# A change to a kernel

A Trainium2 kernel in raw Bass. Each change is traced through the code before it is run; then its result is given, and at the end why.

## The inputs

From the reference program:

~~~python
kernel_name = 'mk_xattn_ffn_d1_seqx_r8_9f8753'
~~~

The reference program's inputs, by name, type and shape:

~~~text
x: float32 [8, 256, 128]
ctx_512: float32 [8, 1601, 64]
L0_xattn_Wq: float32 [128, 128]
L0_xattn_bq: float32 [128]
L0_xattn_Wk: float32 [64, 128]
L0_xattn_bk: float32 [128]
L0_xattn_Wv: float32 [64, 128]
L0_xattn_bv: float32 [128]
L0_ffn_norm_weight: float32 [128]
L0_ffn_router_w: float32 [8, 128]
L0_ffn_sw1: float32 [128, 512]
L0_ffn_sb1: float32 [512]
L0_ffn_sw2: float32 [512, 128]
L0_ffn_sb2: float32 [128]
L0_ffn_ew1: float32 [8, 128, 512]
L0_ffn_eb1: float32 [8, 512]
L0_ffn_ew2: float32 [8, 512, 128]
L0_ffn_eb2: float32 [8, 128]
~~~

## The kernel

This version passes the check below. Parts that the changes do not touch are left out, as marked.

~~~python
from contextlib import ExitStack
import concourse.bass as bass
from concourse import mybir
F32 = mybir.dt.float32
F32R = mybir.dt.float32r
ALU = mybir.AluOpType
ACT = mybir.ActivationFunctionType
AX = mybir.AxisListType.X
P = 128
def wait(eng, sem, value):
    if not (isinstance(value, int) and value <= 0):
        eng.wait_ge(sem, value)
class Chain:
    def __init__(self, eng, sem):
        self.eng, self.sem, self.base, self.n = eng, sem, 0, 0
    def step(self, ins):
        ins.then_inc(self.sem, 1)
        self.n += 1
        self.eng.wait_ge(self.sem, self.base + self.n)
    def enter(self, i, per_round):
        self.first, self.per_round = self.n, per_round
        self.base = (i - 1) * per_round
    def leave(self, rounds):
        assert self.n == self.first + self.per_round, (self.n - self.first, self.per_round)
        self.base, self.n = 0, self.first + rounds * self.per_round
def xattn_moe_kernel(nc, x, ctx, Wq, bq, Wk, bk, Wv, bv, nw, router_w, sw1, sb1, sw2, sb2,
                     ew1, eb1, ew2, eb2, out):
    B, LQ, D = x.shape
    NK, KD = ctx.shape[1:]
    E, _, H = ew1.shape
    T = B * LQ
    NT = T // P
    HB = H // P
    KT = NK // P
    TAIL = NK - KT * P
    TAILE = TAIL + TAIL % 2
    NKT = KT + 1
# ... lines 38 to 47 stand in the diff
    NG = len(GROUPS)
    def tile_rows(j):
# ... lines 50 to 56 stand in the diff
        def sem(name):
            return st.enter_context(nc.semaphore(name))
# ... lines 59 to 69 stand in the diff
        ph1 = ExitStack()
        craw = [sb(f"craw{u}", [P, NKT, KD], F32, ph1) for u in range(2)]
        cnat = sb("cnat", [P, NKT, 2 * KD], F32R, ph1)
        cT = [sb(f"cT{u}", [P, KT * P + TAILE], F32R, ph1) for u in range(2)]
        probs = [sb(f"probs{s}", [P, NK + NK % 2], F32, ph1) for s in range(2)]
# ... lines 75 to 80 stand in the diff
        qh = [sb(f"qh{u}", [P, LQ], F32R, ph1) for u in range(2)]
        ql = [sb(f"ql{u}", [P, LQ], F32R, ph1) for u in range(2)]
        oT = sb("oT", [KD, LQ], F32, ph1)
        st6 = sb("st6", [P, NT, 6], F32, ph1)
# ... lines 85 to 97 left out
        rows = sb("rows", [NCOL, P], F32, ph1)
# ... lines 99 to 103 left out
        wqT = sb("wqT", [P, D], F32, ph1)
        wk2T = sb("wk2T", [P, 2 * KD + 1], F32, ph1)
        wqk = sb("wqk", [P, 2 * KD + 1], F32, ph1)
        rwT = sb("rwT", [P, E], F32, ph1)
# ... lines 108 to 132 stand in the diff
        PV = ps[0:KD, 6, 0:LQ]
        MI = ps[:, 7, :]
        x_in0, x_in1, setup_in = sem("x_in0"), sem("x_in1"), sem("setup_in")
        ctx_in = [sem("ctx_in0"), sem("ctx_in1")]
        cpv_in = [sem("cpv_in0"), sem("cpv_in1")]
        w_in = [sem("w_in0"), sem("w_in1")]
        consts = sem("consts")
        setT, setT_out = sem("setT"), sem("setT_out")
        setM, setM_out = sem("setM"), sem("setM_out")
        c_hi, w_hi = sem("c_hi"), sem("w_hi")
        c_split = sem("c_split")
        w_split = sem("w_split")
        pool_chain, dve_chain = sem("pool_chain"), sem("dve_chain")
        stats1, stats2_out = sem("stats1"), sem("stats2_out")
        ln1, ln2 = sem("ln1"), sem("ln2")
        cT_full, cT_out = sem("cT_full"), sem("cT_out")
        xnT_full, xnT_out = sem("xnT_full"), sem("xnT_out")
        q_full, qh_out, q_out = sem("q_full"), sem("qh_out"), sem("q_out")
        s_done = sem("s_done")
        bias_done = sem("bias_done")
        exp_done = sem("exp_done")
        pt_full = sem("pt_full")
        pt0_out, pt1_out = sem("pt0_out"), sem("pt1_out")
        pv_done, oT_out = sem("pv_done"), sem("oT_out")
        o_done, x1_out = sem("o_done"), sem("x1_out")
# ... lines 158 to 171 stand in the diff
            def load_keys(dst, b, done):
                nc.sync.dma_start(dst[:, 0:KT, :], ctx[b, 0:KT * P, :].rearrange("(p j) d -> p j d", j=KT)).then_inc(done, 16)
                nc.sync.dma_start(dst[0:TAIL, KT, :], ctx[b, KT * P:NK, :]).then_inc(done, 16)
            def load_weights(w1, w2, u):
                nc.sync.dma_start(wraw[u][:, 0:H], w1).then_inc(w_in[u], 16)
                nc.sync.dma_start(wraw[u][:, H:2 * H].rearrange("p (j o) -> p j o", j=HB),
                                  w2.rearrange("(j p) o -> p j o", p=P)).then_inc(w_in[u], 16)
# ... lines 179 to 193 stand in the diff
            load_weights(sw1, sw2, 0)
# ... lines 195 to 204 stand in the diff
                if not (isinstance(b, int) and (b == 0 or b == B - 1)):
                    wait(sp, pv_done, b)
# ... lines 207 to 209 left out
            with sp.Fori(1, PAIRS - 1) as i:
                batch(2 * i, 0, False)
# ... lines 212 to 233 stand in the diff
            gp.affine_select(out=ident[:], in_=ident[:], compare_op=ALU.not_equal, fill=1.0, base=0,
                             pattern=[[-1, P]], channel_multiplier=1).then_inc(consts, 1)
            gp.memset(eps1[:], 1e-5)
            gp.memset(eps2[:], 1e-8)
            ch.step(gp.memset(mhalf[:], -0.5))
            def split_ctx(b, k):
                pool.wait_ge(c_hi, b + 1)
                gp.tensor_tensor(cnat[:, :, KD:2 * KD], craw[k][:], cnat[:, :, 0:KD].bitcast(F32),
                                 ALU.subtract).then_inc(c_split, 1)
            def split_weights(n, e, u):
                pool.wait_ge(w_hi, n + 1)
                gp.tensor_tensor(Wl[:, e, :], wraw[u][:], Wh[:, e, :].bitcast(F32), ALU.subtract).then_inc(w_split, 1)
            def norm1(b):
                wait(pool, xnT_full, b)
                t = bass.ts(b, 2)
                ch.step(gp.tensor_tensor(xn[:], xa[:, t, :], mv1[:, t, 0:1].broadcast_to([P, 2, D]), ALU.subtract))
                gp.tensor_tensor(xn[:], xn[:], rstd1[:, 1, t].unsqueeze(2).broadcast_to([P, 2, D]),
                                 ALU.mult).then_inc(ln1, 1)
                gp.tensor_tensor(xa[:, t, :], xa[:, t, :],
                                 bvB[:].unsqueeze(1).broadcast_to([P, 2, D]), ALU.add).then_inc(xb_out, 1)
# ... lines 254 to 259 stand in the diff
                ch.step(gp.tensor_tensor(lnt[:, 3, :], lnt[:, 2, :], mhalf[:, 0:2], ALU.pow))
                ch.step(gp.tensor_tensor(lnt[:, 4, :], mv2[:, :, 1], lnt[:, 3, :], ALU.mult))
                ch.step(gp.tensor_tensor(lnt[:, 5, :], lnt[:, 4, :], lnt[:, 3, :], ALU.mult))
                ch.step(gp.tensor_tensor(lnt[:, 6, :], lnt[:, 5, :], eps2[:], ALU.add))
                ch.step(gp.tensor_tensor(lnt[:, 7, :], lnt[:, 6, :], mhalf[:, 0:2], ALU.pow))
                ch.step(gp.tensor_tensor(lnt[:, 0, :], lnt[:, 7, :], lnt[:, 3, :], ALU.mult))
                gp.tensor_tensor(yn[:], yn[:], lnt[:, 0, :].unsqueeze(2).broadcast_to([P, 2, D]),
                                 ALU.mult).then_inc(ln2, 1)
            split_ctx(0, 0)
# ... lines 269 to 275 stand in the diff
            def cycle(b, k):
                if not (isinstance(b, int) and b >= B - 2):
                    norm1(b + 2)
                if not (isinstance(b, int) and b < 2):
                    norm2(b - 2)
                split_weights(b, E if isinstance(b, int) and b == 0 else b - 1, k)
                if not (isinstance(b, int) and b >= B - 2):
                    split_ctx(b + 2, k)
            cycle(0, 0)
            cycle(1, 1)
            with pool.Fori(1, PAIRS - 1) as i:
                ch.enter(i, 2 * (1 + 7))
                cycle(2 * i, 0)
                cycle(2 * i + 1, 1)
            ch.leave(PAIRS - 2)
            cycle(B - 2, 0)
            cycle(B - 1, 1)
# ... lines 293 to 318 stand in the diff
            act.wait_ge(setT, 4)
            a.copy(wqT[:], ps[:, 0, 0:D]).then_inc(setT_out, 1)
            a.copy(cols[:], ps[:, 2, 0:NCOL]).then_inc(setT_out, 1)
            a.copy(rwT[:], ps[:, 3, 0:E]).then_inc(setT_out, 1)
            act.wait_ge(setM, 3)
            a.copy(wqk[:], ps[:, 0, 0:2 * KD + 1]).then_inc(setM_out, 1)
            def ctx_groups(b, k, gs):
                for g in gs:
# ... lines 327 to 329 left out
                    a.copy(cT[k][:, j0 * P:j0 * P + w], PT[g % 2][:, 0:w]).then_inc(cT_out, 1)
            def queriesT(b):
                act.wait_ge(xnT_full, b + 1)
                a.copy(xnT[:], MI[:, 0:LQ]).then_inc(xnT_out, 1)
            def queries(b, k):
                act.wait_ge(q_full, b + 1)
                a.activation(qh[k][:], MI[:, 0:LQ], ACT.Identity, bias=bqk[:, 0:1]).then_inc(qh_out, 1)
            def ctx_hi(b, k):
                wait(act, ctx_in[k], (b + (2 - k)) * 16)
                wait(act, cT_full, NG * b)
                a.copy(cnat[:, :, 0:KD], craw[k][:]).then_inc(c_hi, 1)
            def weights_hi(n, e, u):
                wait(act, w_in[u], (n + (2 - u)) * 16)
                a.copy(Wh[:, e, :], wraw[u][:]).then_inc(w_hi, 1)
# ... lines 344 to 371 left out
            def cycle(b, k):
                first = isinstance(b, int) and b == 0
                last = isinstance(b, int) and b == B - 1
                more = not (isinstance(b, int) and b >= B - 2)
                if not last:
                    ctx_groups(b + 1, 1 - k, (0, 1))
                exps(2 * b + 1, k, 1)
                if more:
                    queriesT(b + 2)
                if not last:
                    ctx_groups(b + 1, 1 - k, (2, 3))
                weights_hi(b, E if first else b - 1, k)
                if more:
                    queries(b + 2, k)
                prob_groups(b, k, (0, 1))
                if not last:
                    exps(2 * b + 2, 1 - k, 0)
                if more:
                    ctx_hi(b + 2, k)
                prob_groups(b, k, (2, 3))
                if not first:
                    attn_out(b - 1)
                if not (isinstance(b, int) and b < 2):
                    normedT(b - 2)
            cycle(0, 0)
            cycle(1, 1)
            with act.Fori(1, PAIRS - 1) as i:
                cycle(2 * i, 0)
                cycle(2 * i + 1, 1)
            cycle(B - 2, 0)
            cycle(B - 1, 1)
            weights_hi(B, B - 1, 0)
# ... lines 404 to 410 stand in the diff
                wait(act, split_out, n - 1)
                a.activation(rl[n % 2][:], ps[:, j, :], ACT.Relu, bias=bias).then_inc(relu_out, 1)
            def shared(c):
# ... lines 414 to 423 stand in the diff
                    shared(n // HB - 1)
                if n == YT_AT:
                    normedT(B - 1)
                if n == LOGITS_AT:
# ... lines 428 to 449 stand in the diff
            tr(ps[:, 3, 0:E], rw_s[:], ident[0:E, 0:E]).then_inc(setT, 1)
            pe.wait_ge(setT_out, 6)
            mm(ps[:, 0, 0:2 * KD + 1], wqT[:], wk2T[:], start=True, stop=True).then_inc(setM, 1)
            mm(ps[:, 1, 0:1], wk2T[:, 0:2 * KD], cols[:, BQ:BQ + 1], start=True, stop=True).then_inc(setM, 1)
            mm(ps[:, 2, 0:1], bqrep[:], cols[:, BK:BK + 1], start=True, stop=True).then_inc(setM, 1)
            def ctx_groups(b, gs):
                for g in gs:
# ... lines 457 to 459 left out
                    if isinstance(b, int) and (b == 0 or b == 1 and g < 2):
                        wait(pe, cT_out, NG * b + g - 1)
# ... lines 462 to 470 left out
            def queriesT(b):
                pe.wait_ge(ln1, b + 1)
                wait(pe, x1_out, b - 3)
                wait(pe, q_out, b)
# ... lines 475 to 557 left out
            def cycle(b, k):
                first = isinstance(b, int) and b == 0
# ... lines 560 to 599 left out
            LAG = 3
            def up(n, e, j, xs):
                wait(pe, relu_out, n - 3)
                w = slice(j * P, (j + 1) * P)
                mm(ps[:, j, :], Wh[:, e, w], xTh[:, xs], start=True, stop=False)
                mm(ps[:, j, :], Wh[:, e, w], xTl[:, xs], start=False, stop=False)
                mm(ps[:, j, :], Wl[:, e, w], xTh[:, xs], start=False, stop=True).then_inc(up_done, 1)
            def down(n, e, j, y):
                pe.wait_ge(split_out, n + 1)
                w = slice(H + j * P, H + (j + 1) * P)
                mm(ps[:, y, :], Wh[:, e, w], hh[j][:], start=(j == 0), stop=False)
                mm(ps[:, y, :], Wl[:, e, w], hh[j][:], start=False, stop=False)
                last = mm(ps[:, y, :], Wh[:, e, w], hl[j][:], start=False, stop=(j == HB - 1))
                last.then_inc(down_done, 1)
            def down_shared(n):
                c = n // HB
# ... lines 616 to 644 stand in the diff
                if n >= LAG:
                    down_shared(n - LAG)
                if n == PROJECT_AT:
                    project(B - 1)
                if n == YT_AT:
# ... lines 650 to 676 stand in the diff
            ch = Chain(dve, dve_chain)
            def stats2(b):
# ... lines 679 to 695 left out
            v.tensor_copy(wk2T[:, KD:2 * KD], ps[:, 1, 0:KD]).then_inc(setT_out, 1)
            dve.wait_ge(setT_out, 4)
            v.tensor_copy(wk2T[:, 2 * KD:2 * KD + 1], cols[:, BK:BK + 1]).then_inc(setT_out, 1)
            v.tensor_copy(bqrep[:], cols[:, BQ:BQ + 1].broadcast_to([P, P])).then_inc(setT_out, 1)
# ... lines 700 to 748 left out
            def cycle(b, k):
                later = not (isinstance(b, int) and b < 2)
                if later:
                    x1(b - 2)
                if not (isinstance(b, int) and b == 0):
                    row_sums(b - 1, 1 - k)
                if later:
                    ch.step(stats2(b - 2))
                    wait(dve, ln2, b - 2)
                prob_groups(b, k, (0,))
                if later:
                    moments2()
                prob_groups(b, k, (1, 2, 3))
                if not (isinstance(b, int) and b == B - 1):
                    row_max(2 * b + 2, 1 - k, 0)
                if not (isinstance(b, int) and b >= B - 2):
                    queries(b + 2, k)
                if not (isinstance(b, int) and b == B - 1):
                    row_max(2 * b + 3, 1 - k, 1)
                if later:
                    normedT(b - 2)
# ... lines 770 to 779 left out
            def last_x1(b):
# ... lines 781 to 784 left out
                dve.wait_ge(ln2, b)
                moments2()
            def split_shared(n):
# ... lines 788 to 810 stand in the diff
                split_shared(n)
            last_x1(B - 1)
            for n in range(3, YT_AT):
# ... lines 814 to 817 left out
            dve.wait_ge(nexp, 1)
            ch.step(v.tensor_scalar(pr[:], pr[:], 1.0, None, ALU.add))
            ch.step(v.reciprocal(pr[:], pr[:]))
            v.tensor_tensor(rk[0][:], pr[:].unsqueeze(2).broadcast_to([P, NT, E, E]),
                            pr[:].unsqueeze(3).broadcast_to([P, NT, E, E]), ALU.is_equal).then_inc(equal_out, 1)
# ... lines 823 to 825 left out
            for n in range(LOGITS_AT + 1, TIES_AT):
                split_shared(n)
            dve.wait_ge(ties_out, 1)
# ... lines 829 to 864 stand in the diff
_OUTS = [((8, 256, 128), 'float32')]
def kernel(**inputs):
# ... lines 867 to 883 left out
~~~

## The check

Each version is built for the chip and then run in the instruction-level simulator with its race detector on. The run must end, and the outputs must be finite and agree with the reference within bounds. A version can fail by a data race, a semaphore race, a deadlock, NaN or inf, wrong values, a read of memory that it has not written, or a refusal by the build. The simulator fills memory that was never written with NaN and refuses most reads of bytes that still belong to an earlier tile.

## Change 1, to the kernel above

~~~diff
--- before.py
+++ after.py
@@ -38,10 +38,12 @@
     NE = E + 1
     CH = 512
     NC = T // CH
-    BLK = NE * HB
     SH = NC * HB
-    RB = E * HB
-    NCOL = BLK + 4 + E
+    TOPK = 2
+    KJ = TOPK * NT
+    SLT = TOPK * T // P + E - 1
+    SLW = SLT + SLT % 2
+    NCOL = HB + 4
     PAIRS = B // 2
     assert D == P and LQ == 2 * P and 2 * KD == P and T % CH == 0 and B % 2 == 0
     GROUPS = [(a, min(a + 4, NKT)) for a in range(0, NKT, 4)]
@@ -50,7 +52,8 @@
         return P if j < KT else TAIL
     xt = x.rearrange("b (s p) d -> p (b s) d", p=P)
     ot = out.rearrange("b (s p) d -> p (b s) d", p=P)
-    comb_d = nc.dram_tensor("comb_scratch", (E, T), F32, kind="Internal").ap()
+    yn_d = nc.dram_tensor("normed_scratch", (T + 1, D), F32, kind="Internal").ap()
+    eo_d = nc.dram_tensor("expert_out_scratch", (TOPK * T + SLT * P, D), F32, kind="Internal").ap()
     with ExitStack() as st:
         def sb(name, shape, dt=F32, ctx_=None):
             return (ctx_ or st).enter_context(nc.sbuf_tensor(name, shape, dt))
@@ -59,11 +62,11 @@
         xa = sb("xa", [P, NT, D])
         xTh = sb("xTh", [P, T], F32R)
         xTl = sb("xTl", [P, T], F32R)
-        Wh = sb("Wh", [P, NE, 2 * H], F32R)
-        Wl = sb("Wl", [P, NE, 2 * H], F32R)
+        W = sb("W", [P, 2, NE, 2 * H], F32R)
+        Wh, Wl = W[:, 0], W[:, 1]
         ident = sb("ident", [P, P])
         cols = sb("cols", [P, NCOL])
-        B1, BQ, BK, NW, SB2, EB2 = 0, BLK, BLK + 1, BLK + 2, BLK + 3, BLK + 4
+        B1, BQ, BK, NW, SB2 = 0, HB, HB + 1, HB + 2, HB + 3
         sharedT = sb("sharedT", [P, T])
         rwTh = sb("rwTh", [P, E], F32R)
         rwTl = sb("rwTl", [P, E], F32R)
@@ -75,6 +78,7 @@
         cpv = [sb(f"cpv{u}", [P, NKT, KD], F32, ph1) for u in range(2)]
         pT = [sb(f"pT{u}", [P, NKT, LQ], F32, ph1) for u in range(2)]
         wraw = [sb(f"wraw{u}", [P, 2 * H], F32, ph1) for u in range(2)]
+        zrow = sb("zrow", [1, D], F32, ph1)
         xn = sb("xn", [P, 2, D], F32, ph1)
         yn = sb("yn", [P, 2, D], F32, ph1)
         xnT = sb("xnT", [P, LQ], F32, ph1)
@@ -108,25 +112,54 @@
         bqk = sb("bqk", [P, 2], F32, ph1)
         bqrep = sb("bqrep", [P, P], F32, ph1)
         ph1.close()
-        comb = sb("comb", [P, NT, E])
         pr = sb("pr", [P, NT, E])
         rank = sb("rank", [P, NT, E])
-        den = sb("den", [P, NT])
         lowi = sb("lowi", [P, E, E])
+        low128 = sb("low128", [P, E, E])
         rl = [sb(f"rl{i}", [P, CH]) for i in range(2)]
         hh = [sb(f"hh{j}", [P, CH], F32R) for j in range(HB)]
         hl = [sb(f"hl{j}", [P, CH], F32R) for j in range(HB)]
+        rk = [sb(f"rk{i}", [P, NT, E, E]) for i in range(2)]
+        both = sb("both", [P, NT, E], F32R)
+        first = sb("first", [P, NT, E])
+        msum = [sb("msum", [P, E]), sb("msumR", [P, E], F32R)]
+        cw = [sb(f"cw{i}", [P, NT, E]) for i in range(3)]
+        wts = sb("wts", [P, TOPK, NT])
+        den = sb("den", [P, NT])
+        cmp16 = sb("cmp16", [P, E, NT])
+        cmpE = sb("cmpE", [P, E, E])
+        ntile = sb("ntile", [P, E])
+        off = sb("off", [P, 2, E])
+        slot = sb("slot", [P, TOPK, NT])
+        sloti = sb("sloti", [P, 2, TOPK, NT], mybir.dt.int32)
+        slo = sb("slo", [P, TOPK, NT])
+        shi = sb("shi", [P, TOPK, NT])
+        inv = [sb(f"inv{i}", [P, SLW]) for i in range(5)]
+        cmpT = sb("cmpT", [1, SLT, E])
+        texp = sb("texp", [1, SLT])
+        upper = [sb("upper", [P, P]), sb("upperR", [P, P], F32R)]
+        ones = [sb("ones", [P, P]), sb("onesR", [P, P], F32R)]
+        io1 = sb("io1", [P, P])
+        io128 = sb("io128", [P, SLW])
+        iden = sb("iden", [P, KJ])
+        junk = sb("junk", [P, SLW])
+        ixg = sb("ixg", [P, SLW], mybir.dt.uint32)
+        ixs = sb("ixs", [P, SLW], mybir.dt.uint32)
+        expert_of = sb("expert_of", [1, SLT], mybir.dt.int32)
+        row_in = [sb(f"row_in{i}", [P, 1], mybir.dt.uint32) for i in range(2)]
+        row_out = [sb(f"row_out{i}", [P, 1], mybir.dt.uint32) for i in range(2)]
+        xg = [sb(f"xg{i}", [P, D]) for i in range(2)]
+        txh = [sb(f"txh{i}", [P, P], F32R) for i in range(2)]
+        txl = [sb(f"txl{i}", [P, P], F32R) for i in range(2)]
+        ysb = [sb(f"ysb{i}", [P, D]) for i in range(2)]
+        b1B = sb("b1B", [P, E, H])
+        b2B = sb("b2B", [P, E, D])
         ph2 = ExitStack()
-        rk = [sb(f"rk{i}", [P, NT, E, E], F32, ph2) for i in range(2)]
+        hot_lo = sb("hot_lo", [P, KJ, P], F32R, ph2)
+        hot = sb("hot", [P, KJ, SLW], F32, ph2)
+        hot_id = sb("hot_id", [P, KJ, SLW], F32R, ph2)
         ph2.close()
-        ph3 = ExitStack()
-        combT = sb("combT", [E, T], F32, ph3)
-        ph3.close()
-        tmp = [sb(f"tmp{i}", [P, CH]) for i in range(2)]
-        fin = sb("fin", [P, CH])
-        outs = sb("outs", [P, CH // P, D])
-        acc = sb("acc", [P, CH])
-        cb = sb("cb", [P, E, T])
+        eo = sb("eo", [P, TOPK, NT, D])
         ps = st.enter_context(nc.psum_tensor("ps", [P, 8, 512], F32))
         S = ps[:, 0:4, :].rearrange("p a b -> p (a b)")
         PT = [ps[:, 4, :], ps[:, 5, :]]
@@ -158,14 +191,30 @@
         yT_full, yTh_out, yT_out = sem("yT_full"), sem("yTh_out"), sem("yT_out")
         lg_full = sem("lg_full")
         xb_out, bqk_out, rinv_out = sem("xb_out"), sem("bqk_out"), sem("rinv_out")
-        nexp, comb_done, combT_full, combT_out = sem("nexp"), sem("comb_done"), sem("combT_full"), sem("combT_out")
-        comb_st, cb_in0, cb_in1 = sem("comb_st"), sem("cb_in0"), sem("cb_in1")
+        nexp, sel_out, pos_full, slots_out = sem("nexp"), sem("sel_out"), sem("pos_full"), sem("slots_out")
+        inv_full, tables = sem("inv_full"), sem("tables")
         equal_out, ties_out = sem("equal_out"), sem("ties_out")
-        up_done, relu_out, hh_out, split_out = sem("up_done"), sem("relu_out"), sem("hh_out"), sem("split_out")
+        iotas, iotas_r = sem("iotas"), sem("iotas_r")
+        yn_st, bias_in, eo_in = sem("yn_st"), sem("bias_in"), [sem("eo_in0"), sem("eo_in1")]
+        up_done, relu_out, split_out = sem("up_done"), sem("relu_out"), sem("split_out")
         down_done = sem("down_done")
-        shared_out, tmp_out, acc_out = sem("shared_out"), sem("tmp_out"), sem("acc_out")
-        finT_full, outs_out, out_st = sem("finT_full"), sem("outs_out"), sem("out_st")
-        PROJECT_AT, YT_AT, LOGITS_AT, TIES_AT, COMB_AT = 1, 7, 8, 12, (4, 6, 8, 10)
+        shared_out, sT_full, sT_out = sem("shared_out"), sem("sT_full"), sem("sT_out")
+        rows_out = sem("rows_out")
+        gathered, scattered = [sem("gathered0"), sem("gathered1")], [sem("scattered0"), sem("scattered1")]
+        tx_full, txh_out, txl_out, tup_full, tup_out = sem("tx_full"), sem("txh_out"), sem("txl_out"), sem("tup_full"), sem("tup_out")
+        th_full, thh_out, thl_out, td_full, ty_half, ty_out = sem("th_full"), sem("thh_out"), sem("thl_out"), sem("td_full"), sem("ty_half"), sem("ty_out")
+        comb_out, out_st = sem("comb_out"), sem("out_st")
+        def there(i):
+            return not isinstance(i, int) or 0 <= i < SLT
+        def slot_tiles(eng, cycle):
+            for i in range(4):
+                cycle(i // 2, i % 2)
+            with eng.Fori(2, SLT // 2 - 1) as h:
+                cycle(h, 0)
+                cycle(h, 1)
+            for i in range(SLT // 2 * 2 - 2, SLT + 3):
+                cycle(i // 2, i % 2)
+        PROJECT_AT, YT_AT, LOGITS_AT, TIES_AT = 1, 7, 8, 12
         block = st.enter_context(nc.Block())
         @block.sync
         def _(sp):
@@ -179,15 +228,14 @@
             nc.sync.dma_start(xa[:, 0:4, :], xt[:, 0:4, :]).then_inc(x_in0, 16)
             nc.sync.dma_start(wq_s[:], Wq).then_inc(setup_in, 16)
             nc.sync.dma_start(wk_s[:], Wk).then_inc(setup_in, 16)
-            nc.sync.dma_start(rows[0:E * HB, :], eb1.rearrange("e (j p) -> (e j) p", p=P)).then_inc(setup_in, 16)
-            nc.sync.dma_start(rows[E * HB:BLK, :], sb1.rearrange("(j p) -> j p", p=P)).then_inc(setup_in, 16)
+            nc.sync.dma_start(rows[0:HB, :], sb1.rearrange("(j p) -> j p", p=P)).then_inc(setup_in, 16)
             for r, v in ((BQ, bq), (BK, bk), (NW, nw), (SB2, sb2)):
                 nc.sync.dma_start(rows[r:r + 1, :], v.rearrange("(a p) -> a p", a=1)).then_inc(setup_in, 16)
             nc.sync.dma_start(rw_s[:], router_w).then_inc(setup_in, 16)
             nc.sync.dma_start(wv_s[:], Wv).then_inc(setup_in, 16)
             nc.sync.dma_start(bvB[:], bv.partition_broadcast(P)).then_inc(setup_in, 16)
-            nc.sync.dma_start(rows[EB2:NCOL, :], eb2).then_inc(setup_in, 16)
             sp.wait_ge(consts, 1)
+            nc.sync.dma_start(yn_d[T:T + 1, :], zrow[:]).then_inc(bias_in, 16)
             load_keys(craw[0], 0, ctx_in[0])
             load_keys(craw[1], 1, ctx_in[1])
             nc.sync.dma_start(xa[:, 4:NT, :], xt[:, 4:NT, :]).then_inc(x_in1, 16)
@@ -195,10 +243,15 @@
             load_weights(ew1[0], ew2[0], 1)
             load_keys(cpv[0], 0, cpv_in[0])
             load_keys(cpv[1], 1, cpv_in[1])
+            def store_normed(b):
+                sp.wait_ge(ln2, b + 1)
+                nc.sync.dma_start(yn_d[bass.ts(b, LQ), :].rearrange("(s p) d -> p s d", p=P), yn[:]).then_inc(yn_st, 16)
             def batch(b, u, last):
                 if not last:
                     wait(sp, c_split, b + 1)
                     load_keys(craw[u], b + 2, ctx_in[u])
+                if not (isinstance(b, int) and b < 2):
+                    store_normed(b - 2)
                 if not (last and u == 1):
                     wait(sp, w_split, b + 1)
                     load_weights(ew1[b + 1], ew2[b + 1], u)
@@ -212,22 +265,28 @@
                 batch(2 * i + 1, 1, False)
             batch(B - 2, 0, True)
             batch(B - 1, 1, True)
-            sp.wait_ge(w_split, NE)
-            for c in range(NC):
-                sp.wait_ge(combT_out, c + 1)
-                t = slice(c * CH, (c + 1) * CH)
-                nc.sync.dma_start(comb_d[:, t], combT[:, t]).then_inc(comb_st, 16)
-                sp.wait_ge(comb_st, 16 * (c + 1))
-                nc.sync.dma_start(cb[:, :, t], comb_d[:, t].partition_broadcast(P)).then_inc(
-                    cb_in0 if c == 0 else cb_in1, 16)
-            with sp.Fori(0, NC) as c:
-                sp.wait_ge(outs_out, c + 1)
-                nc.sync.dma_start(ot[:, bass.ts(c, CH // P), :], outs[:]).then_inc(out_st, 16)
-            sp.wait_ge(out_st, 16 * NC)
+            store_normed(B - 2)
+            store_normed(B - 1)
+            sp.wait_ge(x1_out, B)
+            nc.sync.dma_start(b1B[:], eb1.partition_broadcast(P)).then_inc(bias_in, 16)
+            nc.sync.dma_start(b2B[:], eb2.partition_broadcast(P)).then_inc(bias_in, 16)
+            sp.wait_ge(scattered[0], 16 * ((SLT + 1) // 2))
+            sp.wait_ge(scattered[1], 16 * (SLT // 2))
+            for c in range(2):
+                for k in range(TOPK):
+                    t = slice(c * NT // 2, (c + 1) * NT // 2)
+                    nc.sync.dma_start(eo[:, k, t, :], eo_d[k * T:(k + 1) * T, :].rearrange(
+                        "(t p) d -> p t d", p=P)[:, t, :]).then_inc(eo_in[c], 16)
+            for c in range(4):
+                t = slice(c * NT // 4, (c + 1) * NT // 4)
+                sp.wait_ge(comb_out, c + 1)
+                nc.sync.dma_start(ot[:, t, :], xa[:, t, :]).then_inc(out_st, 16)
+            sp.wait_ge(out_st, 16 * 4)
         @block.gpsimd
         def _(pool):
             ch = Chain(pool, pool_chain)
             gp = nc.gpsimd
+            gp.memset(zrow[:], 0.0)
             gp.memset(craw[0][:, KT, :], 0.0)
             gp.memset(craw[1][:, KT, :], 0.0).then_inc(consts, 1)
             ch.step(gp.memset(ident[:], 0.0))
@@ -254,6 +313,7 @@
             def norm2(b):
                 pool.wait_ge(stats2_out, b + 1)
                 wait(pool, yT_full, b)
+                wait(pool, yn_st, b * 16)
                 gp.tensor_tensor(lnt[:, 2, :], mv2[:, :, 1], eps1[:, 0:2], ALU.add)
                 ch.step(gp.tensor_tensor(yn[:], xa[:, bass.ts(b, 2), :],
                                          mv2[:, :, 0].unsqueeze(2).broadcast_to([P, 2, D]), ALU.subtract))
@@ -269,7 +329,7 @@
             pool.wait_ge(stats1, 1)
             ch.step(gp.tensor_tensor(rstd1[:, 0, :], mv1[:, :, 1], eps1[:], ALU.add))
             ch.step(gp.tensor_tensor(rstd1[:, 1, :], rstd1[:, 0, :], mhalf[:], ALU.pow))
-            pool.wait_ge(setup_in, 16 * 12)
+            pool.wait_ge(setup_in, 16 * 10)
             norm1(0)
             split_ctx(1, 1)
             norm1(1)
@@ -293,26 +353,42 @@
             split_weights(B, B - 1, 0)
             norm2(B - 2)
             norm2(B - 1)
-            pool.wait_ge(yT_full, B)
-            ch.step(gp.memset(lowi[:], 1.0))
-            ch.step(gp.affine_select(out=lowi[:], in_=lowi[:], compare_op=ALU.is_gt, fill=0.0, base=0,
-                                     pattern=[[1, E], [-1, E]], channel_multiplier=0))
+            for dst, fill in ((lowi, 1.0), (low128, float(P))):
+                ch.step(gp.memset(dst[:], fill))
+                ch.step(gp.affine_select(out=dst[:], in_=dst[:], compare_op=ALU.is_gt, fill=0.0, base=0,
+                                         pattern=[[1, E], [-1, E]], channel_multiplier=0))
+            gp.memset(ones[0][:], 1.0)
+            ch.step(gp.memset(upper[0][:], 1.0))
+            gp.affine_select(out=upper[0][:], in_=upper[0][:], compare_op=ALU.is_gt, fill=0.0, base=0,
+                             pattern=[[1, P]], channel_multiplier=-1)
+            gp.iota(io1[:], pattern=[[1, P]], base=0, channel_multiplier=0, allow_small_or_imprecise_dtypes=True)
+            gp.iota(io128[:], pattern=[[P, SLW]], base=0, channel_multiplier=0, allow_small_or_imprecise_dtypes=True)
+            gp.iota(iden[:], pattern=[[P, KJ]], base=1, channel_multiplier=1, allow_small_or_imprecise_dtypes=True)
+            gp.iota(junk[:], pattern=[[P, SLW]], base=TOPK * T + 1, channel_multiplier=1,
+                    allow_small_or_imprecise_dtypes=True).then_inc(iotas, 1)
             pool.wait_ge(equal_out, 1)
             gp.tensor_tensor(rk[0][:], rk[0][:], lowi[:].unsqueeze(1).broadcast_to([P, NT, E, E]),
                              ALU.mult).then_inc(ties_out, 1)
-            def sums(c):
-                for e in range(E):
-                    pool.wait_ge(tmp_out, E * c + e + 1)
-                    if e == E - 1:
-                        wait(pool, finT_full, c)
-                    src = sharedT[:, bass.ts(c, CH)] if e == 0 else acc[:]
-                    dst = fin[:] if e == E - 1 else acc[:]
-                    gp.tensor_tensor(dst, src, tmp[e % 2][:], ALU.add).then_inc(acc_out, 1)
-                    pool.wait_ge(acc_out, E * c + e + 1)
-            pool.wait_ge(shared_out, NC)
-            sums(0)
-            with pool.Fori(1, NC) as c:
-                sums(c)
+            def gather(q):
+                gp.indirect_dma_start(xg[q][:], None, yn_d, bass.IndirectOffsetOnAxis(row_in[q][:], 0)).then_inc(gathered[q], 16)
+            def scatter(q):
+                gp.indirect_dma_start(eo_d, bass.IndirectOffsetOnAxis(row_out[q][:], 0), ysb[q][:], None).then_inc(scattered[q], 16)
+            def cycle(h, q):
+                i = 2 * h + q
+                if there(i + 2):
+                    pool.wait_ge(rows_out, i + 3)
+                    gp.engine_nop()
+                    gather(q)
+                if there(i - 3):
+                    pool.wait_ge(ty_out, i - 2)
+                    gp.engine_nop()
+                    scatter(1 - q)
+            pool.wait_ge(yn_st, 16 * B)
+            pool.wait_ge(bias_in, 16 * 3)
+            pool.wait_ge(rows_out, 2)
+            gather(0)
+            gather(1)
+            slot_tiles(pool, cycle)
         @block.scalar
         def _(act):
             a = nc.scalar
@@ -404,7 +480,7 @@
             attn_out(B - 1)
             normedT(B - 2)
             def relu_shared(n):
-                j, bias = n % HB, cols[:, B1 + RB + n % HB:B1 + RB + n % HB + 1]
+                j, bias = n % HB, cols[:, B1 + n % HB:B1 + n % HB + 1]
                 act.wait_ge(up_done, n + 1)
                 wait(act, down_done, n - 3)
                 a.activation(hh[j][:], ps[:, j, :], ACT.Relu, bias=bias)
@@ -414,10 +490,6 @@
                 act.wait_ge(down_done, HB * (c + 1))
                 a.activation(sharedT[:, c * CH:(c + 1) * CH], ps[:, 4 + c % 2, :], ACT.Identity,
                              bias=cols[:, SB2:SB2 + 1]).then_inc(shared_out, 1)
-            def relu(c, m):
-                act.wait_ge(up_done, SH + RB * c + m + 1)
-                act.wait_ge(split_out, SH + RB * c + m - 1)
-                a.activation(rl[m % 2][:], ps[:, m % HB, :], ACT.Relu, bias=cols[:, B1 + m:B1 + m + 1]).then_inc(relu_out, 1)
             for n in range(SH):
                 relu_shared(n)
                 if n % HB == HB - 1 and n > HB:
@@ -428,22 +500,25 @@
                     act.wait_ge(lg_full, 1)
                     a.activation(pr[:].rearrange("p t e -> p (t e)"), MI[:, LQ:LQ + NT * E], ACT.Exp,
                                  scale=-1.0).then_inc(nexp, 1)
-            for m in range(RB):
-                relu(0, m)
-                if m == HB - 1:
-                    shared(NC - 1)
-                if m in COMB_AT:
-                    g = COMB_AT.index(m)
-                    act.wait_ge(combT_full, g + 1)
-                    a.copy(combT[:, g * CH:(g + 1) * CH], MI[0:E, :]).then_inc(combT_out, 1)
-            with act.Fori(1, NC) as c:
-                for m in range(RB):
-                    relu(c, m)
+            shared(NC - 1)
+            def cycle(h, q):
+                i = 2 * h + q
+                if there(i + 1):
+                    tile_x(i + 1, 1 - q)
+                if there(i):
+                    act.wait_ge(th_full, i + 1)
+                    a.activation(hh[q][:], ps[:, 3 + q, :], ACT.Relu).then_inc(thh_out, 1)
+            def tile_x(i, q):
+                act.wait_ge(tx_full, i + 1)
+                wait(act, tup_full, i - 1)
+                a.activation(txh[q][:], ps[:, 7 * q, 0:P], ACT.Copy, scale=cols[:, NW:NW + 1]).then_inc(txh_out, 1)
+            tile_x(0, 0)
+            slot_tiles(act, cycle)
         @block.tensor
         def _(pe):
             mm, tr = nc.tensor.matmul, nc.tensor.transpose
             pe.wait_ge(consts, 2)
-            pe.wait_ge(setup_in, 16 * 12)
+            pe.wait_ge(setup_in, 16 * 10)
             tr(ps[:, 0, 0:D], wq_s[:], ident[:]).then_inc(setT, 1)
             tr(ps[:, 1, 0:KD], wk_s[:], ident[0:KD, 0:KD]).then_inc(setT, 1)
             tr(ps[:, 2, 0:NCOL], rows[:], ident[0:NCOL, 0:NCOL]).then_inc(setT, 1)
@@ -616,29 +691,6 @@
                 if n % HB == 0:
                     wait(pe, shared_out, c - 1)
                 down(n, E, n % HB, 4 + c % 2)
-            def down_routed(c, m):
-                e, j = m // HB, m % HB
-                if j == 0:
-                    if e >= 3:
-                        pe.wait_ge(tmp_out, E * c + e - 2)
-                    elif isinstance(c, int) and c == 0:
-                        pe.wait_ge(shared_out, min(3 + e, NC))
-                    else:
-                        pe.wait_ge(tmp_out, E * (c - 1) + LAST_IN[e] + 1)
-                down(SH + RB * c + m, e, j, 4 + e % 3)
-            LAST_IN = [max(f for f in range(E) if f % 3 == e) for e in range(3)]
-            def out_transposes(c):
-                pe.wait_ge(acc_out, E * (c + 1))
-                wait(pe, outs_out, c)
-                for t in range(CH // P):
-                    last = tr(MI[:, t * P:(t + 1) * P], fin[:, t * P:(t + 1) * P], ident[:])
-                last.then_inc(finT_full, 1)
-            def comb_rows(g):
-                pe.wait_ge(comb_done, 1)
-                wait(pe, combT_out, g)
-                for t in range(CH // P):
-                    last = tr(MI[0:E, t * P:(t + 1) * P], comb[:, g * (CH // P) + t, :], ident[:])
-                last.then_inc(combT_full, 1)
             pe.wait_ge(w_split, NE)
             for n in range(SH):
                 up(n, E, n % HB, slice(n // HB * CH, (n // HB + 1) * CH))
@@ -650,27 +702,64 @@
                     normedT(B - 1, B, B)
                 if n == LOGITS_AT:
                     router()
-            def chunk(c):
-                for m in range(RB):
-                    up(SH + RB * c + m, m // HB, m % HB, bass.ts(c, CH))
-                    if m >= LAG:
-                        down_routed(c, m - LAG)
-                    elif isinstance(c, int) and c == 0:
-                        down_shared(SH + m - LAG)
-                    else:
-                        down_routed(c - 1, RB + m - LAG)
-                    if isinstance(c, int) and c == 0:
-                        if m in COMB_AT:
-                            comb_rows(COMB_AT.index(m))
-                    elif m == 8:
-                        out_transposes(c - 1)
-            chunk(0)
-            pe.wait_ge(combT_out, NC)
-            with pe.Fori(1, NC) as c:
-                chunk(c)
-            for m in range(RB - LAG, RB):
-                down_routed(NC - 1, m)
-            out_transposes(NC - 1)
+            for n in range(SH - LAG, SH):
+                down_shared(n)
+            pe.wait_ge(iotas_r, 1)
+            pe.wait_ge(sel_out, 1)
+            pos, cnt, invp = ps[:, 6, 0:NT * E], ps[:, 6, NT * E:NT * E + E], ps[:, 6, 256:256 + SLW]
+            flat = both[:].rearrange("p t e -> p (t e)")
+            mm(pos, upper[1][:], flat, start=True, stop=False)
+            for t in range(1, NT):
+                mm(ps[:, 6, t * E:NT * E], ones[1][:], flat[:, 0:(NT - t) * E], start=False, stop=(t == NT - 1))
+            mm(cnt, ones[1][:], msum[1][:], start=True, stop=True).then_inc(pos_full, 1)
+            for c in range(NC):
+                pe.wait_ge(shared_out, c + 1)
+                pe.wait_ge(nexp, 1)
+                wait(pe, sT_out, c)
+                for t in range(CH // P):
+                    last = tr(MI[:, t * P:(t + 1) * P], sharedT[:, c * CH + t * P:c * CH + (t + 1) * P], ident[:])
+                last.then_inc(sT_full, 1)
+            for half in range(2):
+                pe.wait_ge(slots_out, half + 1)
+                for j in range(half * KJ // 2, (half + 1) * KJ // 2):
+                    last = mm(invp, hot_lo[:, j, :], hot_id[:, j, :], start=(j == 0), stop=(j == KJ - 1))
+            last.then_inc(inv_full, 1)
+            pe.wait_ge(sT_out, NC)
+            pe.wait_ge(tables, 1)
+            def tile_xT(i, q, n):
+                pe.wait_ge(gathered[q], 16 * n)
+                wait(pe, txl_out, i - 1)
+                tr(ps[:, 7 * q, 0:P], xg[q][:], ident[:]).then_inc(tx_full, 1)
+            def cycle(h, q):
+                i = 2 * h + q
+                if there(i):
+                    e = pe.value_load(expert_of[0:1, bass.ts(i, 1)], min_val=0, max_val=E - 1)
+                    pe.wait_ge(txl_out, i + 1)
+                    wait(pe, tup_out, i - 1)
+                    y = ps[:, 1 + q, :]
+                    mm(y, txh[q][:], W[:, 0, e, 0:H], start=True, stop=False)
+                    mm(y, txl[q][:], W[:, 0, e, 0:H], start=False, stop=False)
+                    mm(y, txh[q][:], W[:, 1, e, 0:H], start=False, stop=True).then_inc(tup_full, 1)
+                if there(i + 1):
+                    tile_xT(i + 1, 1 - q, h + 1 + q)
+                if there(i - 2):
+                    e = pe.value_load(expert_of[0:1, bass.ts(i - 2, 1)], min_val=0, max_val=E - 1)
+                    pe.wait_ge(thl_out, i - 1)
+                    wait(pe, ty_out, i - 3)
+                    for j in range(HB):
+                        w, k = slice(H + j * P, H + (j + 1) * P), slice(j * P, (j + 1) * P)
+                        mm(ps[:, 5 + q, 0:2 * D].rearrange("p (a d) -> p a d", a=2), hh[q][:, k], W[:, :, e, w],
+                           start=(j == 0), stop=False)
+                        last = mm(ps[:, 5 + q, 0:D], hl[q][:, k], W[:, 0, e, w], start=False, stop=(j == HB - 1))
+                    last.then_inc(td_full, 1)
+                if there(i):
+                    pe.wait_ge(tup_out, i + 1)
+                    wait(pe, thl_out, i - 1)
+                    for j in range(HB):
+                        last = tr(ps[:, 3 + q, j * P:(j + 1) * P], rl[q][:, j * P:(j + 1) * P], ident[:])
+                    last.then_inc(th_full, 1)
+            tile_xT(0, 0, 1)
+            slot_tiles(pe, cycle)
         @block.vector
         def _(dve):
             v = nc.vector
@@ -788,23 +877,6 @@
                 dve.wait_ge(relu_out, n + 1)
                 v.tensor_tensor(hl[n % HB][:], rl[n % 2][:], hh[n % HB][:].bitcast(F32),
                                 ALU.subtract).then_inc(split_out, 1)
-            def split(c, m):
-                j = m % HB
-                dve.wait_ge(relu_out, SH + RB * c + m + 1)
-                dve.wait_ge(down_done, SH + RB * c + m - 3)
-                v.tensor_copy(hh[j][:], rl[m % 2][:]).then_inc(hh_out, 1)
-                dve.wait_ge(hh_out, RB * c + m + 1)
-                v.tensor_tensor(hl[j][:], rl[m % 2][:], hh[j][:].bitcast(F32), ALU.subtract).then_inc(split_out, 1)
-            def weigh(c, e):
-                dve.wait_ge(down_done, SH + RB * c + HB * (e + 1))
-                wait(dve, acc_out, E * c + e - 1)
-                v.scalar_tensor_tensor(out=tmp[e % 2][:], in0=ps[:, 4 + e % 3, :], scalar=cols[:, EB2 + e:EB2 + e + 1],
-                                       in1=cb[:, e, bass.ts(c, CH)], op0=ALU.add, op1=ALU.mult).then_inc(tmp_out, 1)
-            def store(c):
-                dve.wait_ge(finT_full, c + 1)
-                wait(dve, out_st, 16 * c)
-                v.tensor_tensor(outs[:], MI[:].rearrange("p (t d) -> p t d", d=D),
-                                xa[:, bass.ts(c, CH // P), :], ALU.add).then_inc(outs_out, 1)
             last_x1(B - 2)
             normedT(B - 2)
             for n in range(0, 3):
@@ -829,36 +901,118 @@
             ch.step(v.tensor_tensor(rk[1][:], rk[1][:], rk[0][:], ALU.add))
             split_shared(TIES_AT)
             ch.step(v.tensor_reduce(rank[:], rk[1][:], AX, ALU.add))
-            ch.step(v.scalar_tensor_tensor(out=comb[:], in0=rank[:], scalar=1.5, in1=pr[:], op0=ALU.is_lt, op1=ALU.mult))
             split_shared(TIES_AT + 1)
-            ch.step(v.tensor_reduce(den[:], comb[:], AX, ALU.add))
+            dve.wait_ge(iotas, 1)
+            v.tensor_copy(upper[1][:], upper[0][:])
+            v.tensor_copy(ones[1][:], ones[0][:]).then_inc(iotas_r, 1)
+            v.tensor_scalar(first[:], rank[:], 0.5, None, ALU.is_lt)
+            ch.step(v.tensor_scalar(both[:], rank[:], 1.5, None, ALU.is_lt))
+            ch.step(v.tensor_reduce(msum[0][:], both[:].bitcast(F32).rearrange("p t e -> p e t"), AX, ALU.add))
+            v.tensor_copy(msum[1][:], msum[0][:]).then_inc(sel_out, 1)
+            for n in range(TIES_AT + 2, SH):
+                split_shared(n)
+            ch.step(v.tensor_tensor(cw[0][:], first[:], pr[:], ALU.mult))
+            ch.step(v.tensor_tensor(cw[1][:], both[:].bitcast(F32), pr[:], ALU.mult))
+            v.tensor_reduce(wts[:, 0, :], cw[0][:], AX, ALU.add)
+            ch.step(v.tensor_tensor(cw[2][:], cw[1][:], cw[0][:], ALU.subtract))
+            ch.step(v.tensor_reduce(wts[:, 1, :], cw[2][:], AX, ALU.add))
+            ch.step(v.tensor_tensor(den[:], wts[:, 0, :], wts[:, 1, :], ALU.add))
             ch.step(v.tensor_scalar(den[:], den[:], 1e-6, None, ALU.add))
             ch.step(v.reciprocal(den[:], den[:]))
-            v.tensor_tensor(comb[:], comb[:], den[:].unsqueeze(2).broadcast_to([P, NT, E]), ALU.mult).then_inc(comb_done, 1)
-            for n in range(TIES_AT + 2, SH):
-                split_shared(n)
-            for m in range(RB):
-                split(0, m)
-                if m in (14, 16, 18):
-                    if m == 14:
-                        dve.wait_ge(cb_in0, 16)
-                    if m == 16:
-                        dve.wait_ge(comb_st, 32)
-                    weigh(0, m // 2 - 7)
-                if m % HB == 3 and m // HB >= 4:
-                    weigh(0, m // HB - 1)
-            dve.wait_ge(cb_in1, 16 * (NC - 1))
-            with dve.Fori(1, NC) as c:
-                for m in range(RB):
-                    split(c, m)
-                    if m == 3:
-                        weigh(c - 1, E - 1)
-                    elif m % HB == 3:
-                        weigh(c, m // HB - 1)
-                    if m == 9:
-                        store(c - 1)
-            weigh(NC - 1, E - 1)
-            store(NC - 1)
+            ch.step(v.tensor_tensor(wts[:], wts[:], den[:].unsqueeze(1).broadcast_to([P, TOPK, NT]), ALU.mult))
+            dve.wait_ge(pos_full, 1)
+            pos, cnt, invp = ps[:, 6, 0:NT * E], ps[:, 6, NT * E:NT * E + E], ps[:, 6, 256:256 + SLW]
+            ch.step(v.tensor_tensor(cmp16[:], cnt.unsqueeze(2).broadcast_to([P, E, NT]),
+                                    io128[:, 0:NT].unsqueeze(1).broadcast_to([P, E, NT]), ALU.is_gt))
+            ch.step(v.tensor_reduce(ntile[:], cmp16[:], AX, ALU.add))
+            ch.step(v.tensor_tensor(cmpE[:], low128[:], ntile[:].unsqueeze(1).broadcast_to([P, E, E]), ALU.mult))
+            ch.step(v.tensor_reduce(off[:, 0, :], cmpE[:], AX, ALU.add))
+            ch.step(v.scalar_tensor_tensor(out=off[:, 1, :], in0=ntile[:], scalar=float(P), in1=off[:, 0, :],
+                                           op0=ALU.mult, op1=ALU.add))
+            ch.step(v.tensor_tensor(cw[0][:], pos.rearrange("p (t e) -> p t e", e=E),
+                                    off[:, 0, :].unsqueeze(1).broadcast_to([P, NT, E]), ALU.add))
+            ch.step(v.tensor_tensor(cw[1][:], cw[0][:], first[:], ALU.mult))
+            ch.step(v.tensor_tensor(cw[2][:], cw[0][:], both[:].bitcast(F32), ALU.mult))
+            v.tensor_reduce(slot[:, 0, :], cw[1][:], AX, ALU.add)
+            ch.step(v.tensor_reduce(slot[:, 1, :], cw[2][:], AX, ALU.add))
+            ch.step(v.tensor_tensor(slot[:, 1, :], slot[:, 1, :], slot[:, 0, :], ALU.subtract))
+            ch.step(v.tensor_copy(sloti[:, 0], slot[:]))
+            ch.step(v.tensor_scalar(sloti[:, 1], sloti[:, 0], P - 1, None, ALU.bitwise_and))
+            ch.step(v.tensor_copy(slo[:], sloti[:, 1]))
+            ch.step(v.tensor_tensor(shi[:], slot[:], slo[:], ALU.subtract))
+            slo_, shi_ = slo[:].rearrange("p k t -> p (k t)"), shi[:].rearrange("p k t -> p (k t)")
+            ch.step(v.tensor_tensor(hot[:], io128[:].unsqueeze(1).broadcast_to([P, KJ, SLW]),
+                                    shi_.unsqueeze(2).broadcast_to([P, KJ, SLW]), ALU.is_equal))
+            v.tensor_tensor(hot_id[:], hot[:], iden[:].unsqueeze(2).broadcast_to([P, KJ, SLW]), ALU.mult)
+            for half in range(2):
+                j = slice(half * KJ // 2, (half + 1) * KJ // 2)
+                v.tensor_tensor(hot_lo[:, j, :], io1[:].unsqueeze(1).broadcast_to([P, KJ // 2, P]),
+                                slo_[:, j].unsqueeze(2).broadcast_to([P, KJ // 2, P]), ALU.is_equal).then_inc(slots_out, 1)
+            ch.step(v.tensor_tensor(cmpT[:], io128[0:1, 0:SLT].unsqueeze(2).broadcast_to([1, SLT, E]),
+                                    off[0:1, 1, :].unsqueeze(1).broadcast_to([1, SLT, E]), ALU.is_ge))
+            ch.step(v.tensor_reduce(texp[:], cmpT[:], AX, ALU.add))
+            v.tensor_scalar(expert_of[:], texp[:], float(E - 1), None, ALU.min)
+            def add_shared(c):
+                dve.wait_ge(sT_full, c + 1)
+                t = slice(c * CH // P, (c + 1) * CH // P)
+                v.tensor_tensor(xa[:, t, :], MI[:].rearrange("p (t d) -> p t d", d=D), xa[:, t, :],
+                                ALU.add).then_inc(sT_out, 1)
+            for c in range(NC):
+                add_shared(c)
+            dve.wait_ge(inv_full, 1)
+            v.tensor_scalar(inv[0][:], invp, 0.5, None, ALU.is_lt)
+            ch.step(v.tensor_scalar(inv[1][:], invp, T + 0.5, float(-T), ALU.is_gt, ALU.mult))
+            v.scalar_tensor_tensor(out=inv[2][:], in0=inv[0][:], scalar=T + 1.0, in1=invp, op0=ALU.mult, op1=ALU.add)
+            ch.step(v.tensor_tensor(inv[3][:], inv[0][:], junk[:], ALU.mult))
+            v.tensor_tensor(inv[2][:], inv[2][:], inv[1][:], ALU.add)
+            ch.step(v.tensor_tensor(inv[4][:], inv[3][:], invp, ALU.add))
+            v.tensor_scalar(ixg[:], inv[2][:], -1.0, None, ALU.add)
+            v.tensor_scalar(ixs[:], inv[4][:], -1.0, None, ALU.add).then_inc(tables, 1)
+            def tile_x(i, q):
+                dve.wait_ge(txh_out, i + 1)
+                v.scalar_tensor_tensor(out=txl[q][:], in0=ps[:, 7 * q, 0:P], scalar=cols[:, NW:NW + 1],
+                                       in1=txh[q][:].bitcast(F32), op0=ALU.mult, op1=ALU.subtract).then_inc(txl_out, 1)
+            def cycle(h, q):
+                i = 2 * h + q
+                if there(i):
+                    e = dve.value_load(expert_of[0:1, bass.ts(i, 1)], min_val=0, max_val=E - 1)
+                    dve.wait_ge(tup_full, i + 1)
+                    v.tensor_tensor(rl[q][:], ps[:, 1 + q, :], b1B[:, e, :], ALU.add).then_inc(tup_out, 1)
+                if there(i + 1):
+                    tile_x(i + 1, 1 - q)
+                if there(i + 3):
+                    rows_in(i + 3, 1 - q)
+                if there(i - 1):
+                    dve.wait_ge(thh_out, i)
+                    v.scalar_tensor_tensor(out=hl[1 - q][:], in0=ps[:, 4 - q, :], scalar=0.0,
+                                           in1=hh[1 - q][:].bitcast(F32), op0=ALU.max, op1=ALU.subtract).then_inc(thl_out, 1)
+                if there(i - 2):
+                    e = dve.value_load(expert_of[0:1, bass.ts(i - 2, 1)], min_val=0, max_val=E - 1)
+                    dve.wait_ge(td_full, i - 1)
+                    wait(dve, scattered[q], 16 * (h - 1))
+                    v.tensor_copy(row_out[q][:], ixs[:, bass.ts(i - 2, 1)])
+                    v.tensor_tensor(ysb[q][:], ps[:, 5 + q, 0:D], b2B[:, e, :], ALU.add).then_inc(ty_half, 1)
+                    dve.wait_ge(ty_half, i - 1)
+                    v.tensor_tensor(ysb[q][:], ps[:, 5 + q, D:2 * D], ysb[q][:], ALU.add).then_inc(ty_out, 1)
+            def rows_in(i, q):
+                v.tensor_copy(row_in[q][:], ixg[:, bass.ts(i, 1)]).then_inc(rows_out, 1)
+            dve.wait_ge(tables, 1)
+            rows_in(0, 0)
+            rows_in(1, 1)
+            dve.wait_ge(bias_in, 16 * 3)
+            tile_x(0, 0)
+            rows_in(2, 0)
+            slot_tiles(dve, cycle)
+            for c in range(4):
+                if c % 2 == 0:
+                    dve.wait_ge(eo_in[c // 2], 32)
+                for k in range(TOPK):
+                    for t in range(c * NT // 4, (c + 1) * NT // 4):
+                        last = v.scalar_tensor_tensor(out=xa[:, t, :], in0=eo[:, k, t, :], scalar=wts[:, k, t:t + 1],
+                                                      in1=xa[:, t, :], op0=ALU.mult, op1=ALU.add)
+                    if k < TOPK - 1:
+                        ch.step(last)
+                last.then_inc(comb_out, 1)
 _INS = ['x', 'ctx_512', 'L0_xattn_Wq', 'L0_xattn_bq', 'L0_xattn_Wk', 'L0_xattn_bk', 'L0_xattn_Wv', 'L0_xattn_bv',
         'L0_ffn_norm_weight', 'L0_ffn_router_w', 'L0_ffn_sw1', 'L0_ffn_sb1', 'L0_ffn_sw2', 'L0_ffn_sb2',
         'L0_ffn_ew1', 'L0_ffn_eb1', 'L0_ffn_ew2', 'L0_ffn_eb2']
~~~

### Trace

1. Hunks in order.
- Constants: NCOL becomes HB+4; TOPK, KJ, SLT and SLW are new.
- DRAM: `yn_d` and `eo_d` replace `comb_d`.
- SBUF: `W` merges Wh and Wl; `zrow` enters the first overlay; many routing tiles, `b1B`, `b2B`, `hot_lo`, `hot`, `hot_id` and `eo` enter the second.
- Semaphores and `slot_tiles` are new.
- SP: setup loads drop to 10; zrow store, `store_normed`, bias loads, eo loads and output stores arrive.
- Pool: iotas, gather and scatter. The `yT_full` wait goes.
- ACT: `tile_x` and relu of transposed tiles.
- PE: position matmuls, inverse matmuls and a tile loop on banks 0,7 / 1,2 / 3,4 / 5,6.
- DVE: selection, slots, tables, tile loop and final combine.

2. Numbers. out is (8,256,128), so B=8, T=2048, NT=16. The expert loads end at `ew1[B-1]` and `weights_hi(B, B-1, 0)`, so E=8. `y = ps[:, 1 + q, :]` takes H=512, so HB=4 and SH=16. KJ=32, SLT=32+7=39, SLW=40.

3. Does `setup_in` still count right? The loads are wq, wk, sb1, four rows, rw, wv, bvB: 10. Both printed waits say `16 * 10`. rows holds HB+4=8 rows. Closed.

4. Can `store_normed` block the SP queue? Pool's cycle b runs norm2(b-2) before split_weights(b), and SP stores b-2 before waiting for w_split b+1. norm2(b-2) needs yn_st (b-2)*16, which store b-3 supplied in SP's preceding batch. No cycle, and only one store is in flight, so intermediate counts are exact.

5. Tile loop trips. The static ones are i=0..3, `Fori(2, 18)` gives i=4..35, then 36..41. Symbolic `there(i+3)` reaches 38, which is legal. rows_out: 2 before the loop, gather(i+2) waits i+3, and rows_in(i+2) is its (i+3)th increment. At i=0 the third comes from `rows_in(2, 0)`. At i=36 gather 38 needs 39, and all 39 are made.

6. gathered: `tile_xT(i + 1, 1 - q, h + 1 + q)`. For q=0, tile 2h+1 is number h+1 of slot 1; for q=1, tile 2h+2 is number h+2 of slot 0. Correct. gather(i+2) overwrites xg[q] only after rows_in(i+2), which follows DVE's tile_x(i), hence txh_out, hence PE's transpose. row_in is protected by the same chain.

7. scattered: tile i-2 in slot q waits 16*(h-1), exactly the previous users. SP finally waits 320 and 304, that is 20 and 19 scatters. eo_in gets two DMAs per half and DVE waits 32.

8. PSUM in the loop. Bank 7q: PE waits txl_out i-1, after both ACT and DVE have read it. Bank 1+q waits tup_out i-1. Bank 3+q waits thl_out i-1, and DVE reads after thh_out. Bank 5+q waits ty_out i-3. hh[q] is rewritten after th_full i+1, which PE issues after down(i-2), and the Trainium skill's TensorE page says matmuls complete in program order. No missing edge.

9. Deadlock? PE up(i) needs txl(i), made in DVE cycle i-1 from tile_xT(i) in PE cycle i-1. Down(i-2) needs thl in DVE cycle i-1. Transpose(i) needs tup_out, DVE's first act in cycle i. Progress holds, and the drain trips 39..41 serve the remaining stages.

10. Accumulation in bank 6. pos starts with start=True and the later matmuls add; `cnt` start clears flags, but pos is finished. invp starts at j=0 after slots_out, behind DVE's pos reads. In bank 5+q the 256-column start comes before the 128-column additions. Fine.

11. Index values. iden gives id = 1+p+128j, so id-1 = kT+token. An empty slot yields T for gather, the zrow row, and TOPK*T+128s+p for scatter, inside eo_d. Off, slot and expert formulas agree: the count of ends ≤ 128s names the expert, capped at 7.

12. Overlay. Which first-overlay bytes are reused, and who waits for them? GROUPS has four entries, because (2, 3) are used, so NKT is 13 to 16. The persistent part is about 107 KB (W alone 73728), and about 15 KB of small tiles follow wraw; with 208 KiB usable the larger NKT are doubtful, so 13 or 14 is likely.

13. First overlay for NKT=13: craw 6656, cnat 6656, cT and probs 24576+16·TAILE, cpv 6656, pT 26624, wraw 8192. zrow then starts at about 79360+16·TAILE, xn 512 later and yn 1536 later. With TAILE between 2 and 128, yn starts between about 80.9 and 82.9 KB (in thousands of bytes).

14. Second overlay: pr to ysb takes about 44.4 KB, b1B ends near 60.8, b2B near 64.9, hot_lo near 81.3, hot near 86.4, hot_id near 91.5. So yn lies under hot_lo or hot, and zrow under hot_lo or the start of hot. For NKT=14 both move about 5.6 KB up and lie under hot or hot_id.

15. Most engine readers are covered. probs, cpv and pT are finished at x1_out B, which SP waits for before b1B and b2B. wraw is read by Pool before `iotas`. PE's last yn transposes precede pos_full. eo is loaded only after all scatters.

16. What of the DMA reader of yn? `store_normed(B - 1)` issues yn → yn_d after ln2 B and raises yn_st to 128. Its only waiter at 128 is Pool's `pool.wait_ge(yn_st, 16 * B)`, placed after `iotas` and ties_out. norm2(B-1) waits only for 112. DVE writes hot after `dve.wait_ge(pos_full, 1)`; pos_full comes from sel_out and iotas_r, neither of which depends on the last store. Nothing printed orders the last store's read before DVE's write.

17. The same holds for zrow: its store signals `bias_in`, and DVE first waits on that at 48, after the hot writes. The DMA page names only the completion semaphore as an ordering; long elapsed time during the shared FFN is not one.

18. Weighing. Queue counts, banks and indices hold. The fault met is an unordered pair: the last normed-row store, and the zrow store, reading bytes that DVE rewrites as hot_lo, hot or hot_id. It rests on the overlay layout, whose small tiles are partly left out; at NKT=16 it would vanish. Forecast: the race detector reports a data race there.

Verdict before the run: it fails with a data race (chance of passing: 45 in 100).

### Result

The version failed with a data race.

~~~text
RaceCondition: Single-core race (core 0)
WRITE(hot) without proper synchronization with prior op READ(yn) that updates yn_st to 128, but this WRITE only waited on yn_st >= 112. The prior op is SDMA packets on HWDGE queue of SP (qSPDynamicHW) engines 0,1,2,3,4,5,6,7,8,9,10,11,12,13,14,15 (#70 on engine 0).
Prior Instruction I-191 :  SP DMACopy wait:S[ln2]>=8 out=[dt.float32@normed_scratch_set+229376:[[128, 128], [16384, 2], [1, 128]]] in=[dt.float32@yn_set:[[256, 128], [128, 2], [1, 128]]] queue=qSPDynamicHW mode=Copy oob_is_err=True cce_op=AluOpType.bypass single_packet=False ant_dge_precooked=True  update:S[yn_st]+=16
Current Instruction I-3546 : DVE TensorTensor wait:S[dve_chain]>=80 out=[dt.float32@hot_set:[[1280, 128], [1, 1280]]] in=[dt.float32@io128_set:[[40, 128], [0, 32], [1, 40]], dt.float32@shi_set:[[32, 128], [1, 32], [0, 40]]] op=AluOpType.is_equal  update:S[dve_chain]++1
~~~

## Trying a fix

Steps 16 and 17 hold. The prior READ(yn), updating yn_st to 128, is `store_normed(B - 1)`; WRITE(hot) has only yn_st >= 112 behind it. Before `hot`, DVE needs yn_st at 128, and bias_in at 48 for zrow, because the later bias loads can mix into a count of 16.

~~~diff
--- before.py
+++ after.py
@@ -942,4 +942,6 @@
             ch.step(v.tensor_tensor(shi[:], slot[:], slo[:], ALU.subtract))
             slo_, shi_ = slo[:].rearrange("p k t -> p (k t)"), shi[:].rearrange("p k t -> p (k t)")
+            dve.wait_ge(yn_st, 16 * B)
+            dve.wait_ge(bias_in, 16 * 3)
             ch.step(v.tensor_tensor(hot[:], io128[:].unsqueeze(1).broadcast_to([P, KJ, SLW]),
                                     shi_.unsqueeze(2).broadcast_to([P, KJ, SLW]), ALU.is_equal))
~~~

Both waits ask for the full totals, 128 and 48, so the reads of yn and zrow end before hot, hot_id and hot_lo are written. SP issues all these DMAs after ln2 and x1_out, which DVE and Pool supply earlier, so no cycle of waits arises. No memory is added. The remaining risk is a fault hidden behind this stop, in the slot arithmetic, the register-indexed tile loop or the scatters, the last two of which the failing run did not complete. Chance of passing: 77 in 100.

The patched version passed the check.

The run confirms that the check passes with both waits, on a simulator and not on a chip. It tests neither alone. `dve.wait_ge(yn_st, 16 * B)` cures the fault; the `bias_in` wait orders more than needed and gives up the overlap of the `b1B` and `b2B` loads with the `hot` writes. "Steps 16 and 17 hold" is false of 17. "SP issues all these DMAs after ln2 and x1_out" is false: the zrow store follows only `sp.wait_ge(consts, 1)`.

## Why change 1 failed

The deciding rule is in the Trainium skill's DMA page: only the full completion count shows that a transfer is done. Before the change no printed DMA read `yn`; its readers were engines, and Pool stood behind `pool.wait_ge(yT_full, B)`. `store_normed` added a reader that those waits do not cover. `zrow` needs no wait of its own, since its store precedes every `yn` store on the same queue, and those stores use all 16 engines.

A chip lacks the ordering too, so stored rows could be corrupted. Most of the shared FFN lies between, so actual harm there is unclear and not run.

The trace in hindsight. Steps 12 to 16 decided it, and step 16 names the exact pair and the 112. The overlay sums recount: `yn` at about 80896+16·TAILE for NKT=13, `hot` from about 81.3 to 86.4 thousand bytes. They rested on NKT=13 or 14; `ctx_512` is [8, 1601, 64], so it is 13.

Step 17 is false: "The same holds for zrow". SP issued that store before every `yn` store. Within one ring a later packet's write, its semaphore increment included, comes after an earlier packet's read. The `yn` stores used engines 0 to 15, so the observed 112 already covers it. Its "names only the completion semaphore" misses what the DMA page says of one queue of one engine: when a later descriptor completes, an earlier one has finished reading. Step 18 repeats the zrow claim. The patched version follows it with a `bias_in` wait, so its pass does not show that this wait is needed.

To carry over. When a change adds a DMA that reads a buffer in a closed overlay, find which later tile takes those bytes and check that its first writer is behind the last transfer's full count, not the previous one's, or behind the full count of a later transfer on the same queue that uses every engine the read used.
